# A change to a kernel

A Trainium2 kernel in Tile. Each change is traced through the code before it is run; then its result is given, and at the end why.

## The inputs

From the reference program:

~~~python
kernel_name = 'mk_gnn_preln_d2_gnn_r8_21e7b8'
~~~

The reference program's inputs, by name, type and shape:

~~~text
x: float32 [12500, 256]
src: int32 [200000]
dst: int32 [200000]
edge_weight: float32 [200000]
edge_weight1: float32 [200000, 1]
L0_gnn_weight: float32 [256, 256]
L1_gnn_Wq: float32 [256, 256]
L1_gnn_bq: float32 [256]
L1_gnn_Wk: float32 [256, 256]
L1_gnn_bk: float32 [256]
L1_gnn_Wv: float32 [256, 256]
L1_gnn_bv: float32 [256]
L1_gnn_Wo: float32 [256, 256]
L1_gnn_bo: float32 [256]
~~~

## The kernel

This version passes the check below.

~~~python
from contextlib import ExitStack
import concourse.bass as bass
from concourse import mybir
from concourse.masks import make_identity
F32 = mybir.dt.float32
I32 = mybir.dt.int32
U8 = mybir.dt.uint8
I16 = mybir.dt.int16
ALU = mybir.AluOpType
AF = mybir.ActivationFunctionType
AX = mybir.AxisListType
PSUM = bass.MemoryType.PSUM
DRAM = bass.MemoryType.DRAM
N, E, D, H, DH = 12500, 200000, 256, 8, 32
P = 128
G = 512
W = G // P
NG = (E + G - 1) // G
NBLK = (NG + P - 1) // P
TAIL = E - (NG - 1) * G
NCH = 3
NB = 8
LAG = NB + 3
PRE = 3
ZC = 20
C2 = 4
PRE0, MSB = 2, 6
SB = 4
SMT = ((-1, 0), (1, 1), (1, 2), (2, 2), (3, 0), (3, 0), (3, 2), (3, 2), (3, 2), (4, 0))
def chain(g, w):
    if g < C2:
        return 1 + w % 2
    return (g * W + w) % NCH
def OHT_ACT(g):
    return g % 2 == 0
NBT = (NG + NB - 1) // NB
NP, NJ, CB, CJ = 125, 100, 2, 4
NEG = -3.0e38
EPS = 1e-5
SW = 125
SCALE = float(DH) ** -0.5
def blk(g):
    return g // P, g % P
class Gnn:
    def __init__(self, tc, ins, out):
        self.tc, self.nc, self.i, self.out = tc, tc.nc, ins, out
    def consts(self, cp):
        nc = self.nc
        self.ident = cp.tile([P, P], F32, name="ident")
        make_identity(nc, self.ident)
        it = cp.tile([P, P], I32, name="it")
        nc.gpsimd.iota(it, pattern=[[1, P]], base=0, channel_multiplier=0)
        self.iof = cp.tile([P, P], F32, name="iof")
        nc.vector.tensor_copy(self.iof, it)
        ic = cp.tile([P, 1], I32, name="ic")
        nc.gpsimd.iota(ic, pattern=[[1, 1]], base=0, channel_multiplier=1)
        self.pcol = cp.tile([P, 1], F32, name="pcol")
        nc.vector.tensor_copy(self.pcol, ic)
        self.npcol = cp.tile([P, 1], F32, name="npcol")
        nc.vector.tensor_scalar(self.npcol, self.pcol, -1.0, None, op0=ALU.mult)
        self.trash = cp.tile([P, 1], F32, name="trash")
        nc.vector.tensor_scalar(self.trash, self.pcol, float(N), None, op0=ALU.add)
        self.lower = cp.tile([P, P], F32, name="lower")
        nc.vector.tensor_scalar(self.lower, self.iof, self.pcol, None, op0=ALU.is_lt)
        nb = NB * H
        self.selg = cp.tile([nb, NB], F32, name="selg")
        self.selh = cp.tile([nb, H], F32, name="selh")
        nc.vector.tensor_reduce(self.selg, self.ident[:nb, :nb].rearrange("p (g h) -> p g h", h=H), op=ALU.add, axis=AX.X)
        nc.vector.tensor_reduce(self.selh, self.ident[:nb, :nb].rearrange("p (g h) -> p h g", h=H), op=ALU.add, axis=AX.X)
        self.eps = cp.tile([P, 1], F32, name="eps")
        nc.vector.memset(self.eps, EPS)
    def load_group_rows(self, t, v, b, pad):
        nc = self.nc
        if b < NBLK - 1:
            nc.sync.dma_start(t, v[b * P * G:(b + 1) * P * G].rearrange("(p e) -> p e", e=G))
            return
        r = NG - 1 - b * P
        s = b * P * G
        nc.vector.memset(t, 0.0 if t.dtype == F32 else 0)
        nc.sync.dma_start(t[:r], v[s:s + r * G].rearrange("(p e) -> p e", e=G))
        nc.sync.dma_start(t[r:r + 1, :TAIL], v[s + r * G:E][None, :])
        if pad:
            nc.sync.dma_start(t[r:r + 1, TAIL:, None],
                              bass.AP(tensor=v.tensor, offset=v.offset + E - 1, ap=[[1, 1], [0, G - TAIL], [1, 1]]))
    def cols(self, rows, ng, outs):
        nc = self.nc
        pc = self.tp.tile([P, W, P], F32, name="tps")
        for w in range(W):
            nc.tensor.transpose(pc[:, w, :ng], rows[:ng, w * P:(w + 1) * P], self.ident[:ng, :ng])
        for o in outs:
            nc.scalar.copy(o[:, :ng, :].rearrange("p g w -> p w g"), pc[:, :, :ng])
    def prep_a(self, b):
        nc, cp, wp = self.nc, self.kp, self.wp
        ng = min(P, NG - b * P)
        di = wp.tile([P, G], I32, name="di", bufs=1)
        self.load_group_rows(di, self.i["dst"], b, True)
        ei = wp.tile([P, G], F32, name="ei", bufs=1)
        self.load_group_rows(ei, self.i["edge_weight"], b, False)
        si = wp.tile([P, G], I32, name="si", bufs=1)
        self.load_group_rows(si, self.i["src"], b, True)
        sh = wp.tile([P, G], I16, name="sh", bufs=1)
        nc.vector.tensor_copy(sh, si)
        nc.sync.dma_start(self.SR[b * P:b * P + ng], sh[:ng])
        df = self.k0.tile([P, G], F32, name=f"df{b}")
        nc.vector.tensor_copy(df, di)
        self.df[b] = df
        gb = cp.tile([P, 4], F32, name=f"gb{b}")
        nc.vector.tensor_scalar(gb[:, 0:1], df[:, 0:1], float(N - P), None, op0=ALU.min)
        nc.vector.tensor_copy(gb[:, 1:2], df[:, 0:1])
        nc.vector.tensor_copy(gb[:, 2:3], df[:, G - 1:G])
        nc.vector.tensor_scalar(gb[:, 3:4], df[:, 0:1], 1.0, None, op0=ALU.add)
        gi = cp.tile([P, 4], I32, name=f"gi{b}")
        nc.vector.tensor_copy(gi, gb)
        self.gb[b], self.gi[b] = gb, gi
        l0 = self.k0.tile([P, G], F32, name=f"l0{b}")
        nc.vector.tensor_scalar(l0, df, gb[:, 0:1], None, op0=ALU.subtract)
        self.l0r[b] = l0
        sf = wp.tile([P, G], F32, name="sf", bufs=1)
        nc.vector.tensor_copy(sf, si)
        c = [self.k0.tile([P, P, W], F32, name=f"c{k}{b}") for k in range(3)]
        ci = cp.tile([P, P, W], I32, name=f"ci{b}")
        self.cols(sf, ng, [c[0], ci])
        self.cols(l0, ng, [c[1]])
        self.cols(ei, ng, [c[2]])
        self.csf[b], self.cl0[b], self.cew[b], self.csi[b] = c[0], c[1], c[2], ci
    def layernorm_relu(self, xt, h, r=P):
        nc, wp = self.nc, self.wp
        st = wp.tile([P, 6], F32, name="st")
        nc.vector.bn_stats(st[:r], xt[:r])
        mv = wp.tile([P, 2], F32, name="mv")
        nc.vector.bn_aggr(mv[:r], st[:r])
        sd = wp.tile([P, 2], F32, name="sd")
        nc.scalar.activation(sd[:r, 0:1], mv[:r, 1:2], AF.Sqrt, bias=self.eps[:r])
        nc.vector.reciprocal(sd[:r, 0:1], sd[:r, 0:1])
        nc.vector.scalar_tensor_tensor(sd[:r, 1:2], mv[:r, 0:1], -1.0, sd[:r, 0:1], op0=ALU.mult, op1=ALU.mult)
        nc.scalar.activation(h[:r], xt[:r], AF.Relu, bias=sd[:r, 1:2], scale=sd[:r, 0:1])
    def load_l0(self, g):
        nc, wp = self.nc, self.wp
        b, p = blk(g)
        v = nc.sync.value_load(self.gi[b][p:p + 1, 0:1], min_val=0, max_val=N - P)
        xt = wp.tile([P, D], F32, name="xt", bufs=PRE0 + 2)
        nc.sync.dma_start(xt, self.i["x"][bass.ds(v, P), :])
        sr = wp.tile([P, W, P], I16, name="sr", bufs=PRE0 + 2)
        nc.sync.dma_start(sr.rearrange("p w e -> p (w e)"),
                          bass.AP(tensor=self.SR.tensor, offset=self.SR.offset + g * G, ap=[[0, P], [1, G]]))
        self.ld[g] = xt, sr
    def group_l0(self, g):
        nc, wp = self.nc, self.wp
        b, p = blk(g)
        xt, sr = self.ld.pop(g)
        h = wp.tile([P, D], F32, name="h")
        self.layernorm_relu(xt, h)
        pt = self.tp.tile([P, 2, P], F32, name="pt", bufs=1)
        for k in range(2):
            nc.tensor.transpose(pt[:, k], h[:, k * P:(k + 1) * P], self.ident)
        ht = wp.tile([P, 2, P], F32, name="ht")
        nc.scalar.copy(ht, pt)
        ph = self.tp.tile([P, D], F32, name="ph", bufs=1)
        for k in range(2):
            nc.tensor.matmul(ph, ht[:, k], self.w0[:, k], start=(k == 0), stop=(k == 1))
        hw = wp.tile([P, D], F32, name="hw")
        nc.scalar.copy(hw, ph)
        S = wp.tile([P, W, P], F32, name="S")
        nc.vector.tensor_tensor(S, sr, self.csf[b][:, p, :, None].to_broadcast([P, W, P]), op=ALU.is_equal)
        oh = wp.tile([P, W, P], F32, name="oh")
        cnt = wp.tile([P, W], F32, name="cnt")
        scr = wp.tile([P, P], F32, name="scr")
        for w in range(W):
            nc.vector.tensor_scalar(oh[:, w], self.iof, self.cl0[b][:, p, w:w + 1], self.cew[b][:, p, w:w + 1],
                                    op0=ALU.is_equal, op1=ALU.mult)
            nc.vector.scalar_tensor_tensor(scr, S[:, w], 1.0, self.lower, op0=ALU.mult, op1=ALU.mult,
                                           accum_out=cnt[:, w:w + 1])
        tr = wp.tile([P, W], F32, name="tr")
        nc.vector.tensor_scalar(tr, cnt, 0.0, self.trash, op0=ALU.is_gt, op1=ALU.mult)
        idx = wp.tile([P, W], I32, name="idx", bufs=MSB)
        nc.vector.tensor_tensor(idx, tr, self.csf[b][:, p], op=ALU.max)
        pct = self.tp.tile([P, W, P], F32, name="pct", bufs=2)
        for w in range(W):
            nc.tensor.matmul(pct[:, w], oh[:, w], S[:, w], start=True, stop=True)
        ct = wp.tile([P, W, P], F32, name="ct")
        nc.scalar.copy(ct, pct)
        ms = wp.tile([P, W, D], F32, name="ms", bufs=MSB)
        for a in range(W // 2):
            pm = self.tp.tile([P, 2, D], F32, name="pm", bufs=2)
            for c in range(2):
                nc.tensor.matmul(pm[:, c], ct[:, 2 * a + c], hw, start=True, stop=True)
            nc.scalar.copy(ms[:, 2 * a:2 * a + 2], pm)
        for w in range(W):
            t = self.A[chain(g, w)]
            nc.gpsimd.indirect_dma_start(
                out=t, out_offset=bass.IndirectOffsetOnAxis(ap=idx[:, w:w + 1], axis=0),
                in_=ms[:, w], in_offset=None, compute_op=ALU.add)
    def init_table(self, k, eng):
        nc = self.nc
        t = self.A[k]
        tv = t[:N].rearrange("(p a) d -> p (a d)", p=NP)
        xv = self.i["x"].rearrange("(p a) d -> p (a d)", p=NP)
        n = NJ // ZC * D
        for j in range(ZC):
            s = slice(j * n, (j + 1) * n)
            yield lambda s=s: eng.dma_start(tv[:, s], self.z[:NP, :n] if k else xv[:, s])
        yield lambda: eng.dma_start(t[N:], self.zrow)
    def zero_agg(self, z, eng):
        w = D + H
        q, m = divmod(N + P, P)
        nz = z.shape[1] // w
        av = self.AG[:P * q].rearrange("(p j) d -> p (j d)", p=P)
        for j in range(0, q, nz):
            n = min(nz, q - j)
            yield lambda j=j, n=n: eng.dma_start(av[:, j * w:(j + n) * w], z[:, :n * w])
        yield lambda: eng.dma_start(self.AG[P * q:], z[:m, :w])
    def prep_b(self):
        nc, cp, wp = self.nc, self.kp, self.wp
        self.wt = {}
        for n in ("q", "k", "v", "o"):
            raw = wp.tile([P, 2, D], F32, name="wraw", bufs=1)
            nc.sync.dma_start(raw, self.i["L1_gnn_W" + n].rearrange("(a p) i -> p a i", p=P))
            pw = self.tp.tile([P, 2, D], F32, name="pm", bufs=2)
            for k in range(2):
                for a in range(2):
                    nc.tensor.transpose(pw[:, k, a * P:(a + 1) * P], raw[:, a, k * P:(k + 1) * P], self.ident)
            self.wt[n] = pw
            if n in "kv":
                if n == "k":
                    self.wkv = self.wk.tile([P, 2, 2 * D], F32, name="wkv", bufs=1)
                o = self.wkv[:, :, (n == "v") * D:(n == "v") * D + D]
            else:
                t = (cp if n == "o" else self.wk).tile([P, 2, D], F32, name="wt" + n, bufs=1)
                self.wt[n] = t
                o = t
            nc.scalar.copy(o, pw)
        self.bias = self.wk.tile([P, 4, D], F32, name="bias", bufs=1)
        for k, n in enumerate(("k", "v", "q", "o")):
            v = self.i["L1_gnn_b" + n]
            nc.sync.dma_start(self.bias[:, k], bass.AP(tensor=v.tensor, offset=v.offset, ap=[[0, P], [1, D]]))
    def rows(self, t, c, n):
        return t[:N].rearrange("(p j) d -> p j d", p=NP)[:, c * n:(c + 1) * n]
    def project(self):
        nc, wp, tp = self.nc, self.wp, self.tp
        X, KV, Q, HT = {}, {}, {}, {}
        def head(i):
            c, j = divmod(i, CB)
            if j == 0:
                a = [wp.tile([NP, CB, D], F32, name=f"a{k}") for k in range(NCH)]
                for k in range(NCH):
                    nc.sync.dma_start(a[k], self.rows(self.A[k], c, CB))
                x1 = X[c] = wp.tile([NP, CB, D], F32, name="x1")
                nc.vector.tensor_add(x1, a[1], a[2])
                nc.vector.tensor_add(x1, x1, a[0])
                xb = wp.tile([NP, CB, D], F32, name="xb")
                nc.gpsimd.tensor_add(xb, x1, self.bias[:NP, 3][:, None, :].to_broadcast([NP, CB, D]))
                nc.gpsimd.dma_start(self.rows(self.x1b, c, CB), xb)
                KV[c] = wp.tile([NP, CB, 2 * D], F32, name="kvo")
                Q[c] = wp.tile([NP, CB, D], F32, name="qo")
            h = wp.tile([P, D], F32, name="h", bufs=4)
            self.layernorm_relu(X[c][:, j], h, NP)
            pt = tp.tile([P, 2, P], F32, name="pt", bufs=2)
            for k in range(2):
                nc.tensor.transpose(pt[:, k, :NP], h[:NP, k * P:(k + 1) * P], self.ident[:NP, :NP])
            ht = HT[i] = wp.tile([P, 2, P], F32, name="ht", bufs=3)
            nc.scalar.copy(ht[:, :, :NP], pt[:, :, :NP])
        def tail(i):
            c, j = divmod(i, CB)
            ht = HT.pop(i)
            pkv = tp.tile([P, 2 * D], F32, name="pkv", bufs=2)
            pq = tp.tile([P, D], F32, name="pq", bufs=2)
            for k in range(2):
                nc.tensor.matmul(pkv[:NP], ht[:, k, :NP], self.wkv[:, k], start=(k == 0), stop=(k == 1))
            for k in range(2):
                nc.tensor.matmul(pq[:NP], ht[:, k, :NP], self.wt["q"][:, k], start=(k == 0), stop=(k == 1))
            nc.vector.tensor_add(KV[c][:, j], pkv[:NP], self.bias[:NP, 0:2].rearrange("p a d -> p (a d)"))
            nc.vector.tensor_add(Q[c][:, j], pq[:NP], self.bias[:NP, 2])
            if j == CB - 1:
                nc.scalar.dma_start(self.rows(self.KV, c, CB), KV.pop(c))
                nc.sync.dma_start(self.rows(self.Q, c, CB), Q.pop(c))
        with self.tc.manual_schedule(engines={mybir.EngineType.PE}):
            for i in range(NJ + 1):
                if i < NJ:
                    head(i)
                if i > 0:
                    tail(i - 1)
    def load_prev_rows(self, t, v, b):
        nc = self.nc
        o = b * P * G
        if b == 0:
            nc.sync.dma_start(t[0:1, 0:1], v[0:1][None, :])
            nc.sync.dma_start(t[0:1, 1:], v[0:G - 1][None, :])
            nc.sync.dma_start(t[1:], v[G - 1:P * G - 1].rearrange("(p e) -> p e", e=G))
        elif b < NBLK - 1:
            nc.sync.dma_start(t, v[o - 1:o - 1 + P * G].rearrange("(p e) -> p e", e=G))
        else:
            r = NG - 1 - b * P
            nc.vector.memset(t, 0)
            nc.sync.dma_start(t[:r], v[o - 1:o - 1 + r * G].rearrange("(p e) -> p e", e=G))
            nc.sync.dma_start(t[r:r + 1, :TAIL + 1], v[o - 1 + r * G:E][None, :])
            nc.sync.dma_start(t[r:r + 1, TAIL + 1:, None],
                              bass.AP(tensor=v.tensor, offset=v.offset + E - 1,
                                      ap=[[1, 1], [0, G - TAIL - 1], [1, 1]]))
    def prep_s(self, b):
        nc, wp = self.nc, self.wp
        ng = min(P, NG - b * P)
        df, gb = self.df[b], self.gb[b]
        base, last = gb[:, 1:2], gb[:, 2:3]
        pi = wp.tile([P, G], I32, name="pi", bufs=1)
        self.load_prev_rows(pi, self.i["dst"], b)
        pf = wp.tile([P, G], F32, name="pf", bufs=1)
        nc.vector.tensor_copy(pf, pi)
        ne = wp.tile([P, 1], F32, name="ne")
        nc.vector.tensor_tensor(ne, base, last, op=ALU.not_equal)
        isl = wp.tile([P, G], F32, name="isl", bufs=1)
        nc.vector.tensor_scalar(isl, df, last, ne, op0=ALU.is_equal, op1=ALU.mult)
        sl = wp.tile([P, G], F32, name="sl", bufs=1)
        nc.vector.tensor_scalar(sl, df, base, None, op0=ALU.subtract)
        bad = wp.tile([P, G], F32, name="bad", bufs=1)
        nc.vector.scalar_tensor_tensor(bad, sl, float(P - 2), isl, op0=ALU.is_gt, op1=ALU.is_gt)
        t = wp.tile([P, G], F32, name="t", bufs=1)
        nc.vector.scalar_tensor_tensor(t, sl, float(P - 1), isl, op0=ALU.subtract, op1=ALU.mult)
        nc.vector.tensor_sub(sl, sl, t)
        nc.vector.tensor_scalar(sl, sl, 0.0, 255.0, op0=ALU.max, op1=ALU.min)
        su = wp.tile([P, G], U8, name="su", bufs=1)
        nc.vector.tensor_copy(su, sl)
        nc.sync.dma_start(self.SL[b * P:b * P + ng], su[:ng])
        nc.vector.tensor_scalar(sl, sl, -1.0, None, op0=ALU.mult)
        self.nsl[b] = self.kp.tile([P, P, W], F32, name=f"nsl{b}")
        self.cols(sl, ng, [self.nsl[b]])
        mk = wp.tile([P, G + 4], F32, name="mk", bufs=1)
        nc.vector.tensor_tensor(t, pf, df, op=ALU.not_equal)
        nc.vector.tensor_scalar(mk[:, :G], t, NEG, None, op0=ALU.mult)
        nc.vector.memset(mk[:, 0:1], NEG)
        nc.vector.memset(mk[:, G:], NEG)
        nc.sync.dma_start(self.MK[b * P:b * P + ng], mk[:ng])
        nc.sync.dma_start(self.PD[b * 2 * P:(b + 1) * 2 * P].rearrange("(p c) -> p c", c=2), gb[:, 1:3])
        nc.vector.tensor_tensor(t, pf, df, op=ALU.is_gt)
        nc.vector.tensor_tensor(bad, bad, t, op=ALU.max)
        nc.vector.tensor_reduce(self.fl[:, b, 1:2], bad, op=ALU.max, axis=AX.X)
        nc.vector.tensor_scalar(bad, self.l0r[b], float(P - 1), None, op0=ALU.is_gt)
        nc.vector.tensor_tensor(bad, bad, t, op=ALU.max)
        nc.sync.dma_start(self.LD[b * P * G:b * P * G + ng * G].rearrange("(p e) -> p e", e=G), self.l0r[b][:ng])
        nc.vector.tensor_reduce(self.fl[:, b, 0:1], bad, op=ALU.max, axis=AX.X)
    def load_last(self, b):
        nc = self.nc
        t = self.ql[b] = self.wp.tile([P, D], F32, name=f"ql{b}", bufs=1)
        nc.gpsimd.indirect_dma_start(out=t, out_offset=None, in_=self.Q,
                                     in_offset=bass.IndirectOffsetOnAxis(ap=self.gi[b][:, 2:3], axis=0))
    def load_l1(self, g):
        nc, wp = self.nc, self.wp
        b, p = blk(g)
        i = g % SB
        if i == 0:
            ns = min(SB, NG - g)
            qt = wp.tile([P, SB, D], F32, name="qt")
            sl = wp.tile([P, SB, G], U8, name="slt")
            nc.sync.dma_start(qt[P - 1:P, :ns], self.ql[b][p:p + ns])
            nc.sync.dma_start(sl[:, :ns].rearrange("p g e -> p (g e)"),
                              bass.AP(tensor=self.SL.tensor, offset=self.SL.offset + g * G, ap=[[0, P], [1, ns * G]]))
            self.sb[g // SB] = qt, sl
        qt, sl = self.sb[g // SB]
        v = self.base[g] = nc.sync.value_load(self.gi[b][p:p + 1, 1:2], min_val=0, max_val=N - 1)
        nc.sync.dma_start(qt[:P - 1, i], self.Q[bass.ds(v, P - 1), :])
        kv = wp.tile([P, W, 2 * D], F32, name="kvt", bufs=LAG + PRE + 1)
        for w in range(W):
            nc.gpsimd.indirect_dma_start(out=kv[:, w], out_offset=None, in_=self.KV,
                                         in_offset=bass.IndirectOffsetOnAxis(ap=self.csi[b][:, p, w:w + 1], axis=0))
        self.ld[g] = qt[:, i], sl[:, i], kv
    def onehot_t(self, g):
        nc = self.nc
        oht = self.wp.tile([P, W, P], F32, name="oht")
        sl = self.ld[g][1].rearrange("p (w e) -> p w e", w=W)
        if OHT_ACT(g):
            nc.scalar.activation(oht, sl, AF.Abs, bias=self.npcol)
            nc.scalar.activation(oht, oht, AF.Relu, bias=1.0, scale=-1.0)
        else:
            nc.vector.tensor_scalar(oht, sl, self.pcol, None, op0=ALU.is_equal)
        self.oht[g] = oht
    def onehot(self, g):
        nc = self.nc
        b, p = blk(g)
        oh = self.wp.tile([P, W, P], F32, name="oh")
        for w in range(W):
            nc.scalar.activation(oh[:, w], self.iof, AF.Abs, bias=self.nsl[b][:, p, w:w + 1])
        nc.scalar.activation(oh, oh, AF.Relu, bias=1.0, scale=-1.0)
        self.oh[g] = oh
    def similarity(self, g):
        nc, wp, tp = self.nc, self.wp, self.tp
        i = g % NB
        qt, _, kv = self.ld[g]
        oht = self.oht.pop(g)
        if i == 0:
            self.sim[g // NB] = wp.tile([P, W, NB, H], F32, name="sim")
        sim = self.sim[g // NB]
        pr = wp.tile([P, W, D], F32, name="pr", bufs=1)
        for a in range(2):
            pq = tp.tile([P, 2, D], F32, name="pq", bufs=3)
            for c in range(2):
                nc.tensor.matmul(pq[:, c], oht[:, 2 * a + c], qt, start=True, stop=True)
            nc.vector.tensor_mul(pr[:, 2 * a:2 * a + 2], pq, kv[:, 2 * a:2 * a + 2, :D])
        nc.vector.tensor_reduce(sim[:, :, i, :], pr.rearrange("p w (h d) -> p w h d", h=H), op=ALU.add, axis=AX.X)
    def softmax_steps(self, k):
        nc, wp, tp = self.nc, self.wp, self.tp
        nb = min(NB, NG - k * NB)
        R = nb * H
        T = {}
        def masks():
            mk = T["mk"] = wp.tile([NB * H, G + 4], F32, name="mkt", bufs=1)
            nc.sync.dma_start(mk[:R], bass.AP(tensor=self.MK.tensor, offset=self.MK.offset + k * NB * (G + 4),
                                              ap=[[G + 4, nb], [0, H], [1, G + 4]]))
        def to_rows():
            sim = self.sim.pop(k)
            ps = T["ps"] = tp.tile([NB * H, G], F32, name="ps", bufs=1)
            for w in range(W):
                nc.tensor.transpose(ps[:R, w * P:(w + 1) * P], sim[:, w, :nb].rearrange("p g h -> p (g h)"), self.ident)
        def fwd():
            f = T["f"] = wp.tile([NB * H, G], F32, name="f", bufs=1)
            nc.vector.tensor_tensor_scan(f[:R], T["mk"][:R, :G], T["ps"][:R], NEG, op0=ALU.add, op1=ALU.max)
        def bwd():
            m = T["m"] = wp.tile([NB * H, G], F32, name="m", bufs=1)
            nc.vector.tensor_tensor_scan(m[:R, ::-1], T["mk"][:R, 1:G + 1][:, ::-1], T["f"][:R, ::-1], NEG,
                                         op0=ALU.add, op1=ALU.max)
        def sub():
            nc.vector.tensor_sub(T["f"][:R], T["ps"][:R], T["m"][:R])
            w = T["w"] = wp.tile([NB * H, NB, 2], F32, name="pmw", bufs=2)
            nc.vector.tensor_tensor(w[:R], self.selg[:R, :, None].to_broadcast([R, NB, 2]),
                                    T["m"][:R, None, ::G - 1].to_broadcast([R, NB, 2]), op=ALU.mult)
        def exp():
            e = T["e"] = wp.tile([NB * H, G], F32, name="e", bufs=1)
            nc.scalar.activation(e[:R], T["f"][:R], AF.Exp, scale=SCALE)
        def ends():
            pe = T["pe"] = tp.tile([H, NB * 2], F32, name="pe", bufs=1)
            nc.tensor.matmul(pe, self.selh[:R], T["w"][:R].rearrange("p g c -> p (g c)"), start=True, stop=True)
        def ends_out():
            nc.scalar.copy(self.pm[:, k * NB * 2:(k + 1) * NB * 2], T["pe"])
        def to_cols():
            pp = T["pp"] = tp.tile([P, W, NB, H], F32, name="pp", bufs=1)
            for w in range(W):
                nc.tensor.transpose(pp[:, w, :nb].rearrange("p g h -> p (g h)"), T["e"][:R, w * P:(w + 1) * P],
                                    self.ident[:R, :R])
        def evac():
            pb = self.pb[k] = wp.tile([P, W, NB, H], F32, name="pb")
            nc.scalar.copy(pb[:, :, :nb], T["pp"][:, :, :nb])
        return masks, to_rows, fwd, bwd, sub, exp, to_cols, evac, ends, ends_out
    def weigh(self, g):
        nc, wp = self.nc, self.wp
        kv = self.ld.pop(g)[2]
        pbi = self.pb[g // NB][:, :, g % NB]
        pv = wp.tile([P, W, D + H], F32, name="pv")
        nc.vector.tensor_tensor(pv[:, :, :D].rearrange("p w (h d) -> p w h d", h=H),
                                kv[:, :, D:].rearrange("p w (h d) -> p w h d", h=H),
                                pbi[:, :, :, None].to_broadcast([P, W, H, DH]), op=ALU.mult)
        nc.scalar.copy(pv[:, :, D:], pbi)
        self.pv[g] = pv
    def aggregate(self, g):
        nc, wp, tp = self.nc, self.wp, self.tp
        oh, pv = self.oh.pop(g), self.pv.pop(g)
        pg = tp.tile([P, D + H], F32, name="pg", bufs=2)
        ne = TAIL if g == NG - 1 else G
        nw = (ne + P - 1) // P
        for w in range(nw):
            r = min(P, ne - w * P)
            nc.tensor.matmul(pg, oh[:r, w], pv[:r, w], start=(w == 0), stop=(w == nw - 1))
        self.pg[g] = pg
    def store_agg(self, g):
        nc = self.nc
        i = g % SB
        if i == 0:
            self.ag = self.wp.tile([P, SB, D + H], F32, name="ag")
        ag = self.ag
        nc.scalar.copy(ag[:, i], self.pg.pop(g))
        nc.sync.dma_start(self.AG[bass.ds(self.base.pop(g) + 1, P - 2), :], ag[1:P - 1, i])
        if i == SB - 1 or g == NG - 1:
            nc.sync.dma_start(self.PR[2 * (g - i):2 * g + 2].rearrange("(g c) d -> c g d", c=2), ag[::P - 1, :i + 1])
    def layer1(self):
        self.ld, self.sim, self.pb, self.oht, self.oh, self.pv, self.pg = {}, {}, {}, {}, {}, {}, {}
        self.ql, self.sb, self.base = {}, {}, {}
        todo = {}
        for b in range(1, NBLK):
            todo[b * P - SB - PRE, 0] = [lambda b=b: self.load_last(b)]
        self.load_last(0)
        for k in range(NBT):
            t = min(k * NB + NB - 1, NG - 1)
            for (dt, pos), f in zip(SMT, self.softmax_steps(k)):
                todo.setdefault((t + dt, pos), []).append(f)
        for key, f in self.merge_steps():
            todo.setdefault(key, []).append(f)
        for g in range(PRE):
            self.load_l1(g)
        self.onehot_t(0)
        for t in range(NG + LAG + 2):
            u = t - LAG
            if t + PRE < NG:
                self.load_l1(t + PRE)
            if t + 1 < NG:
                self.onehot_t(t + 1)
            if 0 <= u < NG:
                self.weigh(u)
            if 0 <= u + 1 < NG:
                self.onehot(u + 1)
            for f in todo.get((t, 0), []):
                f()
            if t < NG:
                self.similarity(t)
            for f in todo.get((t, 1), []):
                f()
            if 0 <= u < NG:
                self.aggregate(u)
            for f in todo.get((t, 2), []):
                f()
            if 0 <= u - 1 < NG:
                self.store_agg(u - 1)
    def merge_steps(self):
        nc, wp, tp = self.nc, self.wp, self.tp
        NR = 2 * NG
        KB = (NR + P - 1) // P
        KF = NR // P
        pd = self.PD
        T = {}
        def big():
            return wp.tile([P, W * 2 * D], F32, name="kvt", bufs=LAG + PRE + 1)
        def size(k):
            return min(P, NR - k * P)
        def loads():
            b = big()
            pdr, S = b[:, :KB * P], b[:, KB * P:2 * KB * P].rearrange("p (k e) -> p k e", k=KB)
            pdc = wp.tile([P, KB], F32, name="pdc", bufs=1)
            nc.sync.dma_start(pdr, bass.AP(tensor=pd.tensor, offset=pd.offset, ap=[[0, P], [1, KB * P]]))
            nc.sync.dma_start(pdc[:, :, None], bass.AP(tensor=pd.tensor, offset=pd.offset, ap=[[1, P], [P, KB], [1, 1]]))
            T.update(pdr=pdr, S=S, pdc=pdc)
        def same():
            pdr, S, pdc = T["pdr"], T["S"], T["pdc"]
            cnt = wp.tile([P, KB], F32, name="cntm", bufs=1)
            tr = wp.tile([P, KB], F32, name="trm", bufs=1)
            scr = wp.tile([P, P], F32, name="scrm", bufs=1)
            T["idx"] = wp.tile([P, KB], I32, name="idxm", bufs=1)
            for k in range(KB):
                nc.vector.tensor_scalar(S[:, k], pdr[:, k * P:(k + 1) * P], pdc[:, k:k + 1], None, op0=ALU.is_equal)
                nc.vector.scalar_tensor_tensor(scr, S[:, k], 1.0, self.lower, op0=ALU.mult, op1=ALU.mult,
                                               accum_out=cnt[:, k:k + 1])
            nc.vector.tensor_scalar(tr, cnt, 0.0, self.trash, op0=ALU.is_gt, op1=ALU.mult)
            nc.vector.tensor_tensor(T["idx"], tr, pdc, op=ALU.max)
            b = big()
            mk, f = b[:H, :NR + 1], b[:H, NR + 2:2 * NR + 2]
            nc.vector.memset(mk[:, 0:1], NEG)
            nc.vector.memset(mk[:, NR:], NEG)
            nc.vector.tensor_tensor(mk[:, 1:NR], pdr[:H, 1:NR], pdr[:H, :NR - 1], op=ALU.not_equal)
            nc.vector.tensor_scalar(mk[:, 1:NR], mk[:, 1:NR], NEG, None, op0=ALU.mult)
            T.update(mk=mk, f=f)
        def load_rows():
            T["rt"] = big()[:, :KB * (D + H)].rearrange("p (k d) -> p k d", k=KB)
            for k in range(KF):
                nc.sync.dma_start(T["rt"][:, k], self.PR[k * P:(k + 1) * P])
        def factors():
            mk, f = T["mk"], T["f"]
            pm = self.pm[:, :NR]
            m = T["m"] = big()[:H, :NR]
            nc.vector.tensor_tensor_scan(f, mk[:, :NR], pm, NEG, op0=ALU.add, op1=ALU.max)
            nc.vector.tensor_tensor_scan(m[:, ::-1], mk[:, 1:][:, ::-1], f[:, ::-1], NEG, op0=ALU.add, op1=ALU.max)
            nc.vector.tensor_sub(f, pm, m)
            nc.scalar.activation(m, f, AF.Exp, scale=SCALE)
        def factor_cols():
            pf = T["pf"] = tp.tile([P, KB, H], F32, name="pe", bufs=1)
            fc = T["fc"] = wp.tile([P, KB, H], F32, name="fc", bufs=1)
            for k in range(KB):
                r = size(k)
                nc.tensor.transpose(pf[:r, k], T["m"][:, k * P:k * P + r], self.ident[:H, :H])
            nc.scalar.copy(fc[:, :KF], pf[:, :KF])
            if KF < KB:
                nc.scalar.copy(fc[:size(KF), KF], pf[:size(KF), KF])
        def load_rest():
            if KF < KB:
                nc.sync.dma_start(T["rt"][:size(KF), KF], self.PR[KF * P:NR])
        def block(k):
            r, rt, fc = size(k), T["rt"], T["fc"]
            sc = wp.tile([P, D + H], F32, name="scm", bufs=2)
            nc.vector.tensor_tensor(sc[:r, :D].rearrange("p (h d) -> p h d", h=H),
                                    rt[:r, k, :D].rearrange("p (h d) -> p h d", h=H),
                                    fc[:r, k, :, None].to_broadcast([r, H, DH]), op=ALU.mult)
            nc.vector.tensor_mul(sc[:r, D:], rt[:r, k, D:], fc[:r, k])
            pg = tp.tile([P, D + H], F32, name="pg", bufs=2)
            nc.tensor.matmul(pg[:r], T["S"][:r, k, :r], sc[:r], start=True, stop=True)
            if k == 0:
                T["ms"] = big()[:, :KB * (D + H)].rearrange("p (k d) -> p k d", k=KB)
            ms = T["ms"][:, k]
            nc.scalar.copy(ms[:r], pg[:r])
            nc.gpsimd.indirect_dma_start(
                out=self.AG, out_offset=bass.IndirectOffsetOnAxis(ap=T["idx"][:r, k:k + 1], axis=0),
                in_=ms[:r], in_offset=None, compute_op=ALU.add)
        t = NG + LAG
        return [((NG - 3, 0), loads), ((NG + 1, 0), same), (((KF * P) // 2 + LAG + 1, 2), load_rows),
                ((NG + 4, 0), factors), ((NG + 4, 2), factor_cols), ((t + 1, 0), load_rest)] + [
                    ((t + 1, 0), lambda k=k: block(k)) for k in range(KB)]
    def output(self):
        nc, wp, tp = self.nc, self.wp, self.tp
        X, AN, O, AT = {}, {}, {}, {}
        def head(i):
            c, j = divmod(i, CJ)
            if j == 0:
                a = wp.tile([NP, CJ, D + H], F32, name="ac")
                nc.sync.dma_start(a, self.rows(self.AG, c, CJ))
                X[c] = wp.tile([NP, CJ, D], F32, name="xc")
                nc.scalar.dma_start(X[c], self.rows(self.x1b, c, CJ))
                s = wp.tile([NP, CJ, H], F32, name="s")
                nc.vector.tensor_scalar(s, a[:, :, D:], 1e-30, None, op0=ALU.max)
                nc.vector.reciprocal(s, s)
                AN[c] = wp.tile([NP, CJ, D], F32, name="an")
                nc.vector.tensor_tensor(AN[c].rearrange("p j (h d) -> p j h d", h=H),
                                        a[:, :, :D].rearrange("p j (h d) -> p j h d", h=H),
                                        s[:, :, :, None].to_broadcast([NP, CJ, H, DH]), op=ALU.mult)
                O[c] = wp.tile([NP, CJ, D], F32, name="o")
            pt = tp.tile([P, 2, P], F32, name="ptc", bufs=2)
            for k in range(2):
                nc.tensor.transpose(pt[:, k, :NP], AN[c][:, j, k * P:(k + 1) * P], self.ident[:NP, :NP])
            at = AT[i] = wp.tile([P, 2, P], F32, name="at")
            nc.scalar.copy(at[:, :, :NP], pt[:, :, :NP])
        def tail(i):
            c, j = divmod(i, CJ)
            at = AT.pop(i)
            po = tp.tile([P, D], F32, name="poc", bufs=3)
            for k in range(2):
                nc.tensor.matmul(po[:NP], at[:, k, :NP], self.wt["o"][:, k], start=(k == 0), stop=(k == 1))
            nc.vector.tensor_add(O[c][:, j], po[:NP], X[c][:, j])
            if j == CJ - 1:
                nc.sync.dma_start(self.rows(self.out, c, CJ), O.pop(c))
        with self.tc.manual_schedule(engines={mybir.EngineType.PE}):
            for i in range(NJ + 1):
                if i < NJ:
                    head(i)
                if i > 0:
                    tail(i - 1)
    def flags(self):
        nc, wp = self.nc, self.wp
        r = wp.tile([P, 2], F32, name="flr")
        nc.vector.tensor_reduce(r, self.fl.rearrange("p b c -> p c b"), op=ALU.max, axis=AX.X)
        pt = self.tp.tile([2, P], F32, name="pt", bufs=1)
        nc.tensor.transpose(pt, r, self.ident)
        m = wp.tile([2, 1], F32, name="flm")
        nc.vector.tensor_reduce(m, pt, op=ALU.max, axis=AX.X)
        self.fi = self.kp.tile([2, 1], I32, name="fi")
        nc.vector.tensor_copy(self.fi, m)
    def flag(self, k):
        return self.nc.values_load(self.fi[k:k + 1, 0:1], min_val=0, max_val=1)
    def edge_cols(self, i, names):
        nc, wp = self.nc, self.wp
        out = []
        for n, v, dt in names:
            t = wp.tile([SW, 1], dt, name="e" + n, bufs=1)
            nc.sync.dma_start(t, v[bass.ds(i * SW, SW)][:, None])
            out.append(t)
        return out
    def gather(self, name, tab, idx, width):
        t = self.wp.tile([SW, width], F32, name=name, bufs=1)
        self.nc.gpsimd.indirect_dma_start(out=t, out_offset=None, in_=tab,
                                          in_offset=bass.IndirectOffsetOnAxis(ap=idx[:, 0:1], axis=0))
        return t
    def row_of(self, col):
        pt = self.tp.tile([SW, SW], F32, name="prow", bufs=1)
        self.nc.tensor.transpose(pt, col.to_broadcast([SW, SW]), self.ident[:SW, :SW])
        return pt
    def same(self, idx):
        nc, wp = self.nc, self.wp
        f = wp.tile([SW, 1], F32, name="sff", bufs=1)
        nc.vector.tensor_copy(f, idx)
        S = wp.tile([SW, SW], F32, name="sS", bufs=1)
        nc.vector.tensor_scalar(S, self.row_of(f), f, None, op0=ALU.is_equal)
        scr = wp.tile([SW, SW], F32, name="sscr", bufs=1)
        cnt = wp.tile([SW, 1], F32, name="scnt", bufs=1)
        nc.vector.scalar_tensor_tensor(scr, S, 1.0, self.lower[:SW, :SW], op0=ALU.mult, op1=ALU.mult, accum_out=cnt)
        nc.vector.tensor_scalar(cnt, cnt, 0.0, self.trash[:SW], op0=ALU.is_gt, op1=ALU.mult)
        first = wp.tile([SW, 1], I32, name="sfirst", bufs=1)
        nc.vector.tensor_tensor(first, cnt, f, op=ALU.max)
        return S, first
    def add_rows(self, tab, S, first, val, width):
        nc = self.nc
        ps = self.tp.tile([SW, width], F32, name="padd", bufs=1)
        nc.tensor.matmul(ps, S, val, start=True, stop=True)
        t = self.wp.tile([SW, width], F32, name="sadd", bufs=1)
        nc.scalar.copy(t, ps)
        nc.gpsimd.indirect_dma_start(out=tab, out_offset=bass.IndirectOffsetOnAxis(ap=first[:, 0:1], axis=0),
                                     in_=t, in_offset=None, compute_op=ALU.add)
    def rest_l0(self):
        tc, nc, I = self.tc, self.nc, self.i
        with tc.If(self.flag(0) > 0), tc.tile_pool(name="ws", bufs=1) as self.wp, \
                tc.tile_pool(name="ps", bufs=1, space=PSUM) as self.tp:
            wp = self.wp
            w0 = wp.tile([P, 2, D], F32, name="w0s")
            nc.sync.dma_start(w0, I["L0_gnn_weight"].rearrange("(k p) o -> p k o", p=P))
            with tc.For_i(0, E // SW, 1) as i:
                si, di, ew, l0 = self.edge_cols(i, (("s", I["src"], I32), ("d", I["dst"], I32),
                                                    ("w", I["edge_weight"], F32), ("l", self.LD, F32)))
                xt = self.gather("sx", I["x"], di, D)
                h = wp.tile([SW, D], F32, name="sh")
                self.layernorm_relu(xt, h, SW)
                pt = self.tp.tile([P, 2, SW], F32, name="spt")
                for k in range(2):
                    nc.tensor.transpose(pt[:, k], h[:, k * P:(k + 1) * P], self.ident[:SW, :SW])
                ht = wp.tile([P, 2, SW], F32, name="sht")
                nc.scalar.copy(ht, pt)
                ph = self.tp.tile([SW, D], F32, name="sph")
                for k in range(2):
                    nc.tensor.matmul(ph, ht[:, k], w0[:, k], start=(k == 0), stop=(k == 1))
                a = wp.tile([SW, 2], F32, name="sa")
                nc.vector.tensor_scalar(a[:, 0:1], l0, 0.0, None, op0=ALU.is_lt)
                nc.vector.scalar_tensor_tensor(a[:, 1:2], l0, float(P - 1), a[:, 0:1], op0=ALU.is_gt, op1=ALU.max)
                nc.vector.tensor_mul(a[:, 0:1], a[:, 1:2], ew)
                msg = wp.tile([SW, D], F32, name="smsg")
                nc.vector.tensor_scalar(msg, ph, a[:, 0:1], None, op0=ALU.mult)
                S, first = self.same(si)
                self.add_rows(self.A[0], S, first, msg, D)
    def rest_l1(self):
        tc, nc, I = self.tc, self.nc, self.i
        with tc.If(self.flag(1) > 0), tc.tile_pool(name="ws", bufs=1) as self.wp, \
                tc.tile_pool(name="ps", bufs=1, space=PSUM) as self.tp:
            wp = self.wp
            zz = wp.tile([P, 4 * (D + H)], F32, name="zag")
            nc.vector.memset(zz, 0.0)
            for f in self.zero_agg(zz, nc.sync):
                f()
            z = wp.tile([P, (N + P + P - 1) // P * H], F32, name="zm")
            nc.vector.memset(z, NEG)
            nm = (N + P) // P
            nc.sync.dma_start(self.MT[:nm * P].rearrange("(p j) d -> p (j d)", p=P), z[:, :nm * H])
            nc.sync.dma_start(self.MT[nm * P:], z[:N + P - nm * P, :H])
            with tc.For_i(0, E // SW, 1) as i:
                si, di = self.edge_cols(i, (("s", I["src"], I32), ("d", I["dst"], I32)))
                q = self.gather("sq", self.Q, di, D)
                kv = self.gather("skv", self.KV, si, 2 * D)
                old = self.gather("sm", self.MT, di, H)
                nc.vector.tensor_mul(q, q, kv[:, :D])
                sim = wp.tile([SW, H], F32, name="ssim")
                nc.vector.tensor_reduce(sim, q.rearrange("p (h d) -> p h d", h=H), op=ALU.add, axis=AX.X)
                nc.sync.dma_start(self.SS[bass.ds(i * SW, SW), :], sim)
                S, first = self.same(di)
                nc.vector.tensor_scalar(S, S, 1.0, -NEG, op0=ALU.subtract, op1=ALU.mult)
                new = wp.tile([SW, H], F32, name="snew")
                for hh in range(H):
                    t = wp.tile([SW, SW], F32, name="smx")
                    nc.vector.tensor_tensor(t, self.row_of(sim[:, hh:hh + 1]), S, op=ALU.add)
                    nc.vector.tensor_reduce(new[:, hh:hh + 1], t, op=ALU.max, axis=AX.X)
                nc.vector.tensor_tensor(new, new, old, op=ALU.max)
                nc.gpsimd.indirect_dma_start(out=self.MT, out_offset=bass.IndirectOffsetOnAxis(ap=first[:, 0:1], axis=0),
                                             in_=new, in_offset=None)
            with tc.For_i(0, E // SW, 1) as i:
                si, di = self.edge_cols(i, (("s", I["src"], I32), ("d", I["dst"], I32)))
                kv = self.gather("skv", self.KV, si, 2 * D)
                m = self.gather("sm", self.MT, di, H)
                sim = wp.tile([SW, H], F32, name="ssim")
                nc.sync.dma_start(sim, self.SS[bass.ds(i * SW, SW), :])
                nc.vector.tensor_sub(sim, sim, m)
                pv = wp.tile([SW, D + H], F32, name="spv")
                nc.scalar.activation(pv[:, D:], sim, AF.Exp, scale=SCALE)
                nc.vector.tensor_tensor(pv[:, :D].rearrange("p (h d) -> p h d", h=H),
                                        kv[:, D:].rearrange("p (h d) -> p h d", h=H),
                                        pv[:, D:][:, :, None].to_broadcast([SW, H, DH]), op=ALU.mult)
                S, first = self.same(di)
                self.add_rows(self.AG, S, first, pv, D + H)
    def layer0(self, ng):
        tc, nc = self.tc, self.nc
        with tc.tile_pool(name="k0", bufs=1) as self.k0, tc.tile_pool(name="w0", bufs=2) as self.wp, \
                tc.tile_pool(name="p0", bufs=1, space=PSUM) as self.tp:
            self.z = self.k0.tile([P, NJ // ZC * D], F32, name="z")
            nc.vector.memset(self.z, 0.0)
            self.zrow = self.z[:, :D]
            self.consts(self.kp)
            self.prep_a(0)
            self.w0 = self.k0.tile([P, 2, D], F32, name="w0")
            nc.sync.dma_start(self.w0, self.i["L0_gnn_weight"].rearrange("(k p) o -> p k o", p=P))
            self.ld = {}
            fill = [f for k in (1, 2, 0) for f in self.init_table(k, nc.sync)]
            fill2 = list(self.zero_agg(self.z[:, :D + H], nc.sync))
            todo = {}
            for b in range(1, NBLK):
                todo[24 * b] = lambda b=b: self.prep_a(b)
            for b in range(NBLK):
                todo[100 + 20 * b] = lambda b=b: self.prep_s(b)
            todo[190] = self.flags
            todo[200] = self.prep_b
            todo[210] = lambda: nc.sync.dma_start(self.Q[N:], self.zrow)
            with tc.manual_schedule(engines={mybir.EngineType.SP}):
                for g in range(PRE0):
                    self.load_l0(g)
                    for _ in range(2 * (ZC + 1) // PRE0):
                        fill.pop(0)()
                for g in range(ng):
                    if g + PRE0 < ng:
                        self.load_l0(g + PRE0)
                    self.group_l0(g)
                    if g in todo:
                        todo[g]()
                    for _ in range(6):
                        if fill:
                            fill.pop(0)()
                    if g >= 180 and g % 2 == 0 and fill2:
                        fill2.pop(0)()
    def run(self, hook=lambda k, n: None, ng=NG):
        tc, nc = self.tc, self.nc
        SP = mybir.EngineType.SP
        self.df, self.gb, self.gi, self.l0r = {}, {}, {}, {}
        self.csf, self.cl0, self.cew, self.csi, self.nsl = {}, {}, {}, {}, {}
        with ExitStack() as es:
            cp = es.enter_context(tc.tile_pool(name="c", bufs=1))
            self.dp = es.enter_context(tc.tile_pool(name="dram", bufs=1, space=DRAM))
            self.kp = cp
            self.KV = self.dp.tile([N, 2 * D], F32, name="KV")
            self.Q = self.dp.tile([N + P, D], F32, name="Q")
            self.SR = self.dp.tile([NG, G], I16, name="SR")
            self.SL = self.dp.tile([NG, G], U8, name="SL")
            self.MK = self.dp.tile([NG, G + 4], F32, name="MK")
            self.PD = self.dp.tile([NBLK * 2 * P], F32, name="PD")
            self.PR = self.dp.tile([2 * NG, D + H], F32, name="PR")
            self.LD = self.dp.tile([NG * G], F32, name="LD")
            self.MT = self.dp.tile([N + P, H], F32, name="MT")
            self.SS = self.dp.tile([E, H], F32, name="SS")
            self.AG = self.dp.tile([N + P, D + H], F32, name="AG")
            self.fl = cp.tile([P, NBLK, 2], F32, name="fl")
            self.pm = cp.tile([H, NBT * NB * 2], F32, name="pm")
            self.x1b = self.dp.tile([N, D], F32, name="x1b")
            self.A = [self.dp.tile([N + P, D], F32, name=f"acc{k}") for k in range(NCH)]
            with tc.tile_pool(name="wk", bufs=1) as self.wk:
                self.layer0(ng)
                self.rest_l0()
                hook(self, "l0")
                with tc.tile_pool(name="wB", bufs=2) as self.wp, \
                        tc.tile_pool(name="pB", bufs=1, space=PSUM) as self.tp:
                    self.project()
            hook(self, "b")
            with tc.tile_pool(name="w1", bufs=2) as self.wp, tc.tile_pool(name="p1", bufs=1, space=PSUM) as self.tp:
                with tc.manual_schedule(engines={SP, mybir.EngineType.PE, mybir.EngineType.DVE,
                                                 mybir.EngineType.Activation, mybir.EngineType.Pool}):
                    self.layer1()
            hook(self, "l1")
            self.rest_l1()
            hook(self, "m")
            with tc.tile_pool(name="w3", bufs=3) as self.wp, tc.tile_pool(name="p3", bufs=1, space=PSUM) as self.tp:
                self.output()
def gnn_kernel(tc, x, src, dst, edge_weight, edge_weight1, L0_gnn_weight, L1_gnn_Wq, L1_gnn_bq, L1_gnn_Wk,
               L1_gnn_bk, L1_gnn_Wv, L1_gnn_bv, L1_gnn_Wo, L1_gnn_bo, out):
    ins = {k: v for k, v in locals().items() if k not in ("tc", "out")}
    Gnn(tc, ins, out).run()
_INS = ['x', 'src', 'dst', 'edge_weight', 'edge_weight1', 'L0_gnn_weight', 'L1_gnn_Wq', 'L1_gnn_bq', 'L1_gnn_Wk',
        'L1_gnn_bk', 'L1_gnn_Wv', 'L1_gnn_bv', 'L1_gnn_Wo', 'L1_gnn_bo']
def kernel(**inputs):
    import numpy as np
    import concourse.bacc as bacc
    import concourse.tile as tile
    from concourse.bass_utils import run_bass_kernel_spmd
    nc = bacc.Bacc("TRN2", target_bir_lowering=False, num_devices=1)
    arrays, args = {}, {}
    for name in _INS:
        a = np.ascontiguousarray(inputs[name])
        arrays["in_" + name] = a
        args[name] = nc.dram_tensor("in_" + name, a.shape, mybir.dt.from_np(a.dtype), kind="ExternalInput").ap()
    args["out"] = nc.dram_tensor("out_0", (N, D), F32, kind="ExternalOutput").ap()
    with tile.TileContext(nc) as tc:
        gnn_kernel(tc, **args)
    r = run_bass_kernel_spmd(nc, [arrays], core_ids=[0])
    return r.results[0]["out_0"]
~~~

## The check

Each version is built for the chip and then run in the instruction-level simulator with its race detector on. The run must end, and the outputs must be finite and agree with the reference within bounds. A version can fail by a data race, a semaphore race, a deadlock, NaN or inf, wrong values, a read of memory that it has not written, or a refusal by the build. The simulator fills memory that was never written with NaN and refuses most reads of bytes that still belong to an earlier tile. Tile gives a tile its slot at its first write; tiles of one tag take their slots in the order in which the code first writes them, while other ready work may be reordered; a deadlock over slots is found when the kernel is built.

## Change 1, to the kernel above

~~~diff
--- before.py
+++ after.py
@@ -465,12 +465,14 @@
             self.ag = self.wp.tile([P, SB, D + H], F32, name="ag")
         ag = self.ag
         nc.scalar.copy(ag[:, i], self.pg.pop(g))
-        nc.sync.dma_start(self.AG[bass.ds(self.base.pop(g) + 1, P - 2), :], ag[1:P - 1, i])
+        st = nc.sync.dma_start(self.AG[bass.ds(self.base.pop(g) + 1, P - 2), :], ag[1:P - 1, i])
+        for m in self.merged:
+            self.tc.declare_no_dep(st.ins, m.ins, reason="rows of later groups")
         if i == SB - 1 or g == NG - 1:
             nc.sync.dma_start(self.PR[2 * (g - i):2 * g + 2].rearrange("(g c) d -> c g d", c=2), ag[::P - 1, :i + 1])
     def layer1(self):
         self.ld, self.sim, self.pb, self.oht, self.oh, self.pv, self.pg = {}, {}, {}, {}, {}, {}, {}
-        self.ql, self.sb, self.base = {}, {}, {}
+        self.ql, self.sb, self.base, self.merged = {}, {}, {}, []
         todo = {}
         for b in range(1, NBLK):
             todo[b * P - SB - PRE, 0] = [lambda b=b: self.load_last(b)]
@@ -580,13 +582,14 @@
                 T["ms"] = big()[:, :KB * (D + H)].rearrange("p (k d) -> p k d", k=KB)
             ms = T["ms"][:, k]
             nc.scalar.copy(ms[:r], pg[:r])
-            nc.gpsimd.indirect_dma_start(
+            st = nc.gpsimd.indirect_dma_start(
                 out=self.AG, out_offset=bass.IndirectOffsetOnAxis(ap=T["idx"][:r, k:k + 1], axis=0),
                 in_=ms[:r], in_offset=None, compute_op=ALU.add)
+            self.merged.append(st)
         t = NG + LAG
         return [((NG - 3, 0), loads), ((NG + 1, 0), same), (((KF * P) // 2 + LAG + 1, 2), load_rows),
                 ((NG + 4, 0), factors), ((NG + 4, 2), factor_cols), ((t + 1, 0), load_rest)] + [
-                    ((t + 1, 0), lambda k=k: block(k)) for k in range(KB)]
+                    ((NG + 7 + k // 2 if k < KF else t + 1, 2), lambda k=k: block(k)) for k in range(KB)]
     def output(self):
         nc, wp, tp = self.nc, self.wp, self.tp
         X, AN, O, AT = {}, {}, {}, {}
~~~

### Trace

1. The diff, hunk by hunk.
 - `store_agg`: the SP store of 126 AG rows is kept as `st`, and for each entry of `self.merged` the dependency is removed by `declare_no_dep`.
 - `layer1`: `self.merged` starts as an empty list.
 - `block(k)`: the accumulating indirect DMA into AG is kept and appended to `self.merged`.
 - Schedule list: blocks 0 to KF-1 move from `(t + 1, 0)` to `(NG + 7 + k // 2, 2)`, and the last block moves to `(t + 1, 2)`. This touches the PSUM tag `pg` (bufs=2), the tag `kvt`, `scm`, `rt`, `fc`, `S` and `idx`.

2. Numbers. NG = 391, TAIL = 320, LAG = 11, NR = 782, KB = 7, KF = 6. The loop runs t = 0..403. Blocks 0 and 1 now run at t = 398, blocks 2 and 3 at 399, blocks 4 and 5 at 400, all at position 2. Block 6 runs at 403, position 2. Previously all seven ran at 403, position 0.

3. Are the inputs of block 0 written by t = 398? `same` runs at 392 and gives `S` and `idx`. `factors` and `factor_cols` run at 395 and give `fc`. `load_rows` runs at (384 + 12, 2) = (396, 2) and reads PR rows 0..767, which are groups 0..383. Group 383 is stored when t - 12 = 383, at t = 395, and 383 % 4 = 3 triggers its PR store. All sources precede the block. Block 6 needs `load_rest` at (403, 0), after group 390's store at t = 402, so it is in order too.

4. Do the later stores touch the same AG rows as the early blocks? For sorted dst, blocks 0..5 add to nodes up to last(383), while store g >= 386 starts at base(g) + 1, above those nodes. Duplicate rows, however, go to `self.trash`, row N + p. A store reaches base + 126; with about 32 nodes a group, base(388) is near 12416 and its store ends near 12542, past N = 12500. Even partitions p >= 2 are commonly duplicates, since base(g+1) often equals last(g). So the last stores can overlap trash rows of the adds with the dependency removed. The Trainium skill's DMA page says nothing orders DMAs except the completion semaphore. This is a candidate data race, if the run gets that far.

5. Can block 0 get its PSUM slot? `pg = tp.tile([P, D + H], F32, name="pg", bufs=2)` shares its tag with `aggregate`. At trip t, `aggregate(t - 11)` comes before position 2, and `store_agg(t - 12)` comes after it.
 - t = 397: aggregate(386) writes a pg; the trip ends with store_agg(385), which frees the pg of 385.
 - t = 398: aggregate(387) writes the other pg. At position 2, the pg tiles of 386 and 387 are both live. Their only readers, `nc.scalar.copy(ag[:, i], self.pg.pop(g))`, lie ahead: 386 at the end of this trip, 387 at the end of the next.
 - Block 0 now writes a third pg with `nc.tensor.matmul(pg[:r], ...)`. Both slots are held.

6. Could the scheduler move the copy of 386 in front? `layer1` runs under `manual_schedule` with SP, PE, DVE, Activation and Pool, so Activation keeps code order. There, `nc.scalar.copy(ms[:r], pg[:r])` of block 0 stands before the copy of group 386. That copy needs block 0's matmul; the matmul needs the slot of group 386; that slot needs the copy of group 386, which stands behind block 0's copy. Block 1, in the same trip, adds to the same queue. The cycle closes without any dependence on data or timing.

7. Did the old position have this cycle? At t = 403, position 0, store_agg(390) had already run at t = 402 and aggregate ran for no further group. No aggregate pg was live, and the blocks' own pg tiles alternate, each copied immediately. The old place was free; the move creates the cycle.

8. Remaining places. `big()` for `ms` at 398 takes a `kvt` slot of 15. The last load_l1 is at t = 387, and `weigh(387)` pops its tile at t = 398 before position 2, leaving only groups 388 to 390 and a few merge tiles, so there is room. `scm` has two buffers, each released by the following matmul. Neither adds a fault.

9. Weighing. The trash-row overlap in step 4 is a possible race, reached only if the program schedules. The `pg` cycle in steps 5 and 6 is certain on every run, since three tiles need two slots with the freeing copy queued behind the blocked one. A slot deadlock is found while building, so it should be met first: the forecast is a deadlock at trip 398.

Verdict before the run: it deadlocks (chance of passing: 3 in 100).

### Result

The version deadlocked.

~~~text
DeadlockException: Deadlock detected!
Tile pg_56472 (needed by I-56473, InstMatmult from kernel.py::580) is waiting for a slot of tag 'pg' (without tag= or offset=, a tile's tag is its name) of pool 'p1' (bufs=2); all of that tag's slots are held by pg_56448, pg_56464.
Tile scm_56504 (needed by I-56505, InstTensorTensor from kernel.py::575) is waiting for a slot of tag 'scm' (without tag= or offset=, a tile's tag is its name) of pool 'w1' (bufs=2); all of that tag's slots are held by scm_56469, scm_56479.
If the tiles on a line above must be live at the same time, raise bufs= for their tag or give some of them another tag.
  line 854, in kernel: with tile.TileContext(nc) as tc:
~~~

## Trying a fix

Step 5 found it, step 6 closes it: 'pg_56472', the block matmul's tile, waits behind 'pg_56448' and 'pg_56464'; the waiting 'scm_56504' follows. Blocks need PSUM slots no uncopied aggregate holds; 'pq' is idle after group 390. Step 4's trash overlap needs rows beyond every store.

~~~diff
--- before.py
+++ after.py
@@ -203,5 +203,5 @@
     def zero_agg(self, z, eng):
         w = D + H
-        q, m = divmod(N + P, P)
+        q, m = divmod(N + 2 * P, P)
         nz = z.shape[1] // w
         av = self.AG[:P * q].rearrange("(p j) d -> p (j d)", p=P)
@@ -538,4 +538,6 @@
                                                accum_out=cnt[:, k:k + 1])
             nc.vector.tensor_scalar(tr, cnt, 0.0, self.trash, op0=ALU.is_gt, op1=ALU.mult)
+            nc.vector.tensor_scalar(cnt, cnt, 0.0, float(P), op0=ALU.is_gt, op1=ALU.mult)
+            nc.vector.tensor_add(tr, tr, cnt)
             nc.vector.tensor_tensor(T["idx"], tr, pdc, op=ALU.max)
             b = big()
@@ -577,5 +579,5 @@
                                     fc[:r, k, :, None].to_broadcast([r, H, DH]), op=ALU.mult)
             nc.vector.tensor_mul(sc[:r, D:], rt[:r, k, D:], fc[:r, k])
-            pg = tp.tile([P, D + H], F32, name="pg", bufs=2)
+            pg = tp.tile([P, D + H], F32, name="pq", bufs=3)
             nc.tensor.matmul(pg[:r], T["S"][:r, k, :r], sc[:r], start=True, stop=True)
             if k == 0:
@@ -812,5 +814,5 @@
             self.MT = self.dp.tile([N + P, H], F32, name="MT")
             self.SS = self.dp.tile([E, H], F32, name="SS")
-            self.AG = self.dp.tile([N + P, D + H], F32, name="AG")
+            self.AG = self.dp.tile([N + 2 * P, D + H], F32, name="AG")
             self.fl = cp.tile([P, NBLK, 2], F32, name="fl")
             self.pm = cp.tile([H, NBT * NB * 2], F32, name="pm")
~~~

The last similarity runs at t = 390, so all three 'pq' slots are free at 398, and each block's copy follows its matmul; PSUM stays at eight banks. Merge duplicates go to rows N + 128 and above, while stores end by N + 125. Zeroing becomes 100 steps against 106 pops. The remaining risk is that removing the add dependencies also loses an order between overlapping stores that ran through an add. Chance of passing: 72 in 100.

The patched version passed the check.

The run confirms that the blocks get slots at their early trips; the patched version was not run on a chip. Moving them to `pq` cures the slot cycle and keeps the earlier places and the removed dependencies. It costs 128 more AG rows and two small Vector instructions. The trash-row hunks were not tested alone, so their need is not proven. By the code's order, position 0, where one aggregate `pg` is live, would leave the blocks a slot as well; that was not tried.

## Why change 1 failed

A slot is freed only after its readers, and the engines listed in `manual_schedule` keep code order. When every slot of a tag is held, the copy of a tile that still needs one must therefore not stand, in the order its engine keeps, in front of the only copy that can free one. The message shows both `pg` slots held, and the code shows the order: at trip 398 the tiles of groups 386 and 387 hold them, and block 0's copy stands in front of the copy of group 386. Before the change, the blocks ran at trip 403, after `store_agg(390)` at 402, so no aggregate tile was live and each block's copy freed its own slot.

On a chip. The build stops while the instructions are being ordered, so no program exists and nothing reaches a chip.

The trace in hindsight. The forecast was right. Steps 5 and 6 decided it, and step 7 rightly gave the old position as free. Step 4 is too narrow, though not wrong, in "stores 388 to 390 can overlap trash rows": by its own estimate base(387) is 387 × 32 = 12384, and its store reaches 12510, past 12500, so 387 belongs too. That step also rests on a guess, sorted and evenly spread dst. Its possible race was never run: the build stopped first, and the patched version puts the merge's trash rows past every store. Step 8's `scm` note holds as a release rule, but the message shows that tag stalled as well, as a consequence.

To carry over. When a step that takes a slot of a shared tag is moved earlier in a manually ordered loop, count the tiles of that tag live at the new place. If they hold every slot, check that the instructions which free one do not wait, through data or through any engine's fixed order, for the moved step.
